# A change to a kernel

A Trainium2 kernel in raw Bass. Each change is traced through the code before it is run; then its result is given, and at the end why.

## The inputs

The reference program's inputs, by name, type and shape:

~~~text
x: float32 [6250, 256]
src: int32 [100000]
dst: int32 [100000]
edge_type_16: int32 [100000]
L0_gnn_relvectors: float32 [16, 256]
L0_gnn_w_ih: float32 [768, 256]
L0_gnn_w_hh: float32 [768, 256]
L0_gnn_b_ih: float32 [768]
L0_gnn_b_hh: float32 [768]
L0_ffn_sW1: float32 [256, 256]
L0_ffn_sb1: float32 [256]
L0_ffn_sW2: float32 [256, 128]
L0_ffn_sb2: float32 [128]
L0_ffn_sW3: float32 [128, 256]
L0_ffn_sb3: float32 [256]
L0_ffn_eW1: float32 [4, 256, 128]
L0_ffn_eb1: float32 [4, 128]
L0_ffn_eW2: float32 [4, 128, 64]
L0_ffn_eb2: float32 [4, 64]
L0_ffn_eW3: float32 [4, 64, 256]
L0_ffn_eb3: float32 [4, 256]
L0_ffn_gW: float32 [256, 4]
L0_ffn_gb: float32 [4]
L1_gnn_W: float32 [256, 256]
L1_gnn_b: float32 [256]
L1_ffn_Wr: float32 [256, 8]
L1_ffn_br: float32 [8]
L1_ffn_ln_g: float32 [8, 256]
L1_ffn_ln_b: float32 [8, 256]
L1_ffn_W1: float32 [8, 256, 1024]
L1_ffn_b1: float32 [8, 1024]
L1_ffn_W2: float32 [8, 1024, 256]
L1_ffn_b2: float32 [8, 256]
~~~

## The kernel

This version passes the check below. Parts that the changes do not touch are left out, as marked.

~~~python
from contextlib import ExitStack
import concourse.bass as bass
# ... lines 3 to 8 stand in the diff
AX = mybir.AxisListType.X
ds = bass.ds
P = 128
N = 6250
D = 256
C = D // P
NE = 100000
RELS = 16
NT = (N + P - 1) // P
NPAD = NT * P
GW = 4
GROUPS = NT // GW
W = GW * P
EP, EJ = 112, 7
CHUNKS = EP * EJ
U = 4
M = 4
MH = 8
KCOLS = CHUNKS + U
PARTS = 3
BIG = float(1 << 20)
EPS = 1e-5
H = 1024
HC = H // P
E0 = 4
E1 = 8
TT = 256
SUB = TT // P
CAP = NPAD + TT
RW = D + 1
CREDIT = 1
LOOP = "the loop's bounds and the edge windows keep it inside"
def program(nc, a, out):
    assert NT == GROUPS * GW + 1 and EP * EJ * P >= NE
    def narrow(value, low, high):
        return nc.s_assert_within(value, low, high, skip_runtime_bounds_check_because=LOOP)
    with ExitStack() as ctx:
        def sem(name):
            return ctx.enter_context(nc.semaphore(name))
        def sb(name, shape, dt, where=None):
            return (where or ctx).enter_context(nc.sbuf_tensor(name, shape, dt))
        bank = [ctx.enter_context(nc.psum_tensor(f"bank{i}", [P, 512], F32)) for i in range(8)]
        table1 = nc.dram_tensor("table1", (NPAD, PARTS * D), BF16).ap()
        table2 = nc.dram_tensor("table2", (NPAD, PARTS * D), BF16).ap()
        routed = nc.dram_tensor("routed", (E1 * CAP, RW), F32).ap()
        results = nc.dram_tensor("results", (2 * NPAD + TT, D), F32).ap()
# ... lines 55 to 57 left out
        ones = sb("ones", [P, P], F32)
        eps = sb("eps", [P, 1], F32)
        zeros = sb("zeros", [P, W], F32)
        inv_deg = sb("inv_deg", [P, NT], F32)
        row_wt = sb("row_wt", [P, NT * 2], F32)
        place = sb("place", [P, NT * 2], I32)
        filler = sb("filler", [P, SUB, RW], F32)
        lists = sb("lists", [1, 3 * E1 + 1], I32)
        ts_idx = sb("ts_idx", [P, GW, E1], F32)
        def x_cols(first, count):
            return x_res[:, ds(first * D, count * D)]
# ... lines 69 to 71 left out
        srcT = sb("srcT", [P, KCOLS], I32, graph)
        windows = sb("windows", [1, 3 * NT], I32, graph)
        rounds = sb("rounds", [1, NT + 1], I32, graph)
        early = sb("early", [1, NT], I32, graph)
        tbase = sb("tbase", [P, NT], F32, graph)
        iota_row = sb("iota_row", [P, P], BF16, graph)
        zlhs = zeros[:, 0:P // 2].bitcast(BF16)
        zrhs = zeros[:, 0:2 * D // 2].bitcast(BF16)
# ... lines 80 to 82 left out
        idx = sb("idx", [P, M * U], I32, graph)
# ... lines 84 to 100 left out
        def settled(eng):
            eng.sem_inc(waits_passed, 1)
        class Chain:
            def __init__(self, eng, name, per):
                self.eng, self.sem, self.per = eng, sem(name), per
            def begin(self, round_):
                base = round_ * self.per
                self.base, self.n = base if isinstance(base, int) else self.eng.snap(base), 0
            def link(self, instruction):
                self.n += 1
                instruction.then_inc(self.sem, 1)
                self.eng.wait_ge(self.sem, self.base + self.n)
            def end(self):
                assert self.n <= self.per, self.n
                if self.n < self.per:
                    self.eng.sem_inc(self.sem, self.per - self.n)
        def first_window(g):
            return 0 if isinstance(g, int) and g == 0 else g * GW - (GW - 1)
        def ln_stats(dve, chain, var_ready, std_ready, g, w, w0):
            settled(dve)
# ... lines 121 to 123 left out
            settled(dve)
# ... lines 125 to 129 left out
        def ln_apply(w0, w):
            for i in range(w):
                last = nc.vector.tensor_scalar(h4[:, i, :], x_cols(w0 + i, 1), mean_var[:, i, 0:1],
                                               rstd[:, i:i + 1], ALU.subtract, ALU.mult)
            return last
        def ln_sqrt(act, var_ready, std_ready, g, w):
            act.wait_ge(var_ready, g + 1)
            nc.scalar.activation(stdev[:, 0:w], mean_var[:, 0:w, 1], ACT.Sqrt,
                                 bias=eps[:, 0:1]).then_inc(std_ready, 1)
# ... lines 139 to 166 left out
        edge_i = [sb(f"edge_i{n}", [P, EJ * P], I32, setup) for n in range(3)]
        edge_f = [sb(f"edge_f{n}", [P, EJ * P], F32, setup) for n in range(3)]
        iw = [sb(f"iw{n}", [P, n_], I32, setup) for n, n_ in enumerate((P, NT, NT * EJ, EJ, GW * E1))]
# ... lines 170 to 177 left out
        coli = sb("coli", [64, 2], I32, setup)
# ... lines 179 to 202 left out
        with nc.Block() as block:
            @block.sync
            def _(sp):
# ... lines 206 to 210 left out
                for n, name in enumerate(("dst", "src", "edge_type_16")):
# ... lines 212 to 218 left out
                sp.sem_inc(s_left, CREDIT)
                def store(g, w):
                    sp.wait_ge(s_lo, CREDIT + 2 * g + (2 if w > 1 else 1))
                    sp.dma_start(table1[ds(g * W, w * P), :].rearrange("(t p) d -> p t d", p=P),
                                 part[:, 0:w, :]).then_inc(s_out, 16)
                    sp.wait_ge(s_out, 16 * g + 16)
                    sp.sem_inc(s_left, 1)
                with sp.Fori(0, GROUPS) as g:
                    store(g, GW)
                store(GROUPS, 1)
            @block.gpsimd
            def _(pool):
# ... lines 231 to 236 left out
                nc.gpsimd.memset(filler[:, :, :], 0.0).then_inc(filler_clear, 1)
                pool.wait_ge(filler_clear, 1)
                nc.gpsimd.iota(filler[:, :, D:RW].bitcast(I32), pattern=[[1, SUB], [1, 1]], base=2 * NPAD,
                               channel_multiplier=SUB)
                nc.gpsimd.memset(ident[:, :], 0.0).then_inc(consts_ready, 1)
                nc.gpsimd.memset(ones[:, :], 1.0).then_inc(consts_ready, 1)
                nc.gpsimd.memset(zeros[:, :], 0.0).then_inc(consts_ready, 1)
# ... lines 244 to 247 left out
                nc.gpsimd.affine_select(out=ustrict[:, :], in_=ones[:, :], compare_op=ALU.is_gt, fill=0.0,
                                        base=0, pattern=[[1, P]], channel_multiplier=-1).then_inc(consts_ready, 1)
            @block.scalar
            def _(act):
                n = 0
                def load(dst, src):
                    nonlocal n
                    n += 1
                    act.dma_start(dst, src, allow_slow_non_contiguous=True).then_inc(loads_done, 16)
# ... lines 257 to 280 left out
                weights["loads"] = n
                def group(g, w):
                    ln_sqrt(act, s_var, s_std, g, w)
                    for half in range((w + 1) // 2):
# ... lines 285 to 287 left out
                        act.wait_ge(s_left, g + CREDIT)
                        nc.scalar.activation(part[:, lo:lo + k, 0:D], h4[:, lo:lo + k, :],
                                             ACT.Copy).then_inc(s_hi, 1)
                    for half in range((w + 1) // 2):
# ... lines 292 to 294 left out
                        nc.scalar.activation(part[:, lo:lo + k, D:2 * D], rest[:, half, 0:k, :],
                                             ACT.Copy).then_inc(s_mid, 1)
                    for half in range((w + 1) // 2):
# ... lines 298 to 300 left out
                        nc.scalar.activation(part[:, lo:lo + k, 2 * D:3 * D], rest[:, half, 0:k, :],
                                             ACT.Copy).then_inc(s_lo, 1)
                act.wait_ge(consts_ready, 4)
                act.sem_inc(s_mid, CREDIT)
                act.sem_inc(s_lo, CREDIT)
                with act.Fori(0, GROUPS) as g:
# ... lines 307 to 310 left out
            def _(dve):
                chain = Chain(dve, "setup_chain", 64)
                chain.begin(0)
# ... lines 314 to 325 left out
                nc.vector.tensor_scalar(kmb[:, :], iw[3][:, :], BIG, None, ALU.subtract)
# ... lines 327 to 338 left out
                low = bmm[0:EP, 1, :].unsqueeze(1).to_broadcast([EP, NT, EJ])
                nc.vector.tensor_tensor(ov[0:EP], top, wlow[0:EP], ALU.is_ge)
                chain.link(nc.vector.scalar_tensor_tensor(ov2[0:EP], wlow[0:EP], float(P), low, ALU.add, ALU.is_gt))
# ... lines 342 to 348 left out
                for n in range(3):
                    dst = (dstT, srcT, typeT)[n]
                    view = dst[:, 0:CHUNKS].rearrange("p (k j) -> p j k", j=EJ)
# ... lines 352 to 362 left out
                chain.link(nc.vector.tensor_scalar(col[0:NT, 4:5], col[0:NT, 2:3], 1.0, None, ALU.subtract))
                chain.link(nc.vector.tensor_tensor(col[0:NT, 5:6], col[0:NT, 3:4], col[0:NT, 4:5], ALU.min))
                chain.link(nc.vector.tensor_tensor(col[0:NT, 6:7], col[0:NT, 2:3], col[0:NT, 5:6], ALU.subtract))
# ... lines 366 to 382 left out
                for n, (dst, blocks) in enumerate(((wihT, 6), (whhT, 6), (gcnT, 2))):
                    for c in range(C):
                        for j0 in range(0, blocks, 4):
# ... lines 386 to 388 left out
                            nc.vector.tensor_copy(dst[:, c, j0 * P:(j0 + k) * P],
                                                  bank[(turned - 1) % 6][:, 0:k * P]).then_inc(raw_copied, 1)
                dve.wait_ge(loads_done, 16 * weights["loads"])
                chain.link(nc.vector.tensor_tensor(brz[:, :], bih[:, 0:4], bhh[:, 0:4], ALU.add))
                chain.end()
                chain = Chain(dve, "table1_chain", 4)
                dve.wait_ge(x_loaded, 16)
                dve.wait_ge(x_tail_loaded, 16)
                def group(g, w):
                    chain.begin(g)
                    ln_stats(dve, chain, s_var, s_std, g, w, g * GW)
                    nc.vector.tensor_copy(ln_mean[:, ds(g * GW, w)], mean_var[:, 0:w, 0])
                    nc.vector.tensor_copy(ln_rstd[:, ds(g * GW, w)], rstd[:, 0:w])
                    dve.wait_ge(s_mid, CREDIT + 2 * g)
                    ln_apply(g * GW, w).then_inc(s_h, 1)
                    dve.wait_ge(s_h, g + 1)
                    for half in range((w + 1) // 2):
                        k, lo = min(2, w - 2 * half), 2 * half
                        dve.wait_ge(s_hi, 2 * g + half + 1)
                        dve.wait_ge(s_lo, CREDIT + 2 * g)
                        nc.vector.tensor_tensor(rest[:, half, 0:k, :], h4[:, lo:lo + k, :],
                                                part[:, lo:lo + k, 0:D], ALU.subtract).then_inc(s_r1, 1)
                    for half in range((w + 1) // 2):
                        k, lo = min(2, w - 2 * half), 2 * half
                        dve.wait_ge(s_mid, CREDIT + 2 * g + half + 1)
                        nc.vector.tensor_tensor(rest[:, half, 0:k, :], rest[:, half, 0:k, :],
                                                part[:, lo:lo + k, D:2 * D], ALU.subtract).then_inc(s_r2, 1)
# ... lines 416 to 420 left out
            def _(pe):
# ... lines 422 to 441 left out
                pe.wait_ge(loads_done, 16 * weights["loads"])
# ... lines 443 to 466 left out
        def window_values(eng, t):
            first = eng.value_load(windows[0:1, ds(t, 1)], min_val=0, max_val=CHUNKS - 1)
# ... lines 469 to 473 left out
        def sp_indices(sp, q):
            def block_indices(n, k):
                slot = ring(sp, n, M)
                sp.wait_ge(q.rows_ready, n + 1)
                sp.dma_start(idx[:, ds(slot, U)], srcT[:, ds(k, U)],
                             allow_slow_non_contiguous=True).then_inc(q.idx_landed, 16)
                sp.wait_ge(q.idx_landed, n * 16 + 16)
                settled(sp)
            with sp.Fori(0, NT) as t:
                first, blocks, before = window_values(sp, t)
# ... lines 484 to 488 left out
        def pool_begin(pool, q, column):
            pool.sem_inc(q.rows_ready, M - 1)
            pool.dma_start(spare[:, column:column + 1], zeros[:, 0:1],
                           allow_slow_non_contiguous=True).then_inc(q.landed[M - 1], 16)
        def pool_rounds(pool, q, r0, r1):
            with pool.Fori(r0, r1) as r:
                for m in range(M):
# ... lines 496 to 507 left out
                    pool.sem_inc(q.rows_ready, 1)
        def pool_end(pool, q, r):
            pool.wait_ge(q.landed[M - 1], r * (16 * U) + 16)
            pool.sem_inc(q.rows_ready, 1)
        def rounds_value(eng, t, low):
            return eng.value_load(rounds[0:1, ds(t, 1)], min_val=low, max_val=NT * CHUNKS // (U * M) + 1)
        def dve_onehots(dve, q, t, late):
            first, blocks, before = window_values(dve, t)
# ... lines 516 to 537 left out
        def pe_window(pe, q, t, acc):
            first, blocks, before = window_values(pe, t)
            wide, low = acc
# ... lines 541 to 543 left out
            with pe.Fori(0, blocks) as j:
# ... lines 545 to 548 left out
                for s in range(U):
                    at, hot_at = ds(narrow(slot + s, 0, M * U - 1), 1), ds(narrow(hot_slot + s, 0, MH * U - 1), 1)
# ... lines 551 to 624 left out
        def pe_d1(pe, g, w):
# ... lines 626 to 635 left out
            pe.wait_ge(S["hi_done"], CREDIT + 2 * g)
            pe.wait_ge(S["r1_done"], CREDIT + 2 * g)
# ... lines 638 to 683 left out
        def pe_d3(pe, g, w):
# ... lines 685 to 708 left out
            for pair in range(2):
                pe.wait_ge(S["l1_act"], 6 * g + 4 + 2 * pair)
# ... lines 711 to 715 left out
        def pe_d4(pe, g, w):
# ... lines 717 to 726 left out
            for half, lo, k in halves(w):
                for i in range(lo, lo + k):
                    acc = bank[3 + half][:, (i - lo) * D:(i - lo + 1) * D]
# ... lines 730 to 734 left out
            for half, lo, k in halves(w):
                for i in range(lo, lo + k):
                    acc = bank[3 + half][:, (i - lo) * D:(i - lo + 1) * D]
# ... lines 738 to 741 left out
        def pe_d5(pe, g, w):
            turn(g, w, 1, 5, "h2_ready", "h2T_ps", pe)
            pe.wait_ge(S["h2T_sb"], g + 1)
            for half, lo, k in halves(w):
                for i in range(lo, lo + k):
                    o = slice((i - lo) * D, (i - lo + 1) * D)
# ... lines 748 to 750 left out
                    last = nc.tensor.matmul(bank[3 + half][:, o], ones[0:1, :], gcn_b[:, :], start=False, stop=True)
                last.then_inc(S["xt_ps"], per_half(w))
        def act_d1(act, g, w):
            n = w * P
            act.wait_ge(S["hT_ps"], g + 1)
            for c in range(C):
                last = nc.scalar.activation(hT[:, c, 0:n], bank[c][:, 0:n], ACT.Copy)
            last.then_inc(S["hT_sb"], 1)
            act.wait_ge(S["ct_ps"], g + 1)
            nc.scalar.activation(ctT[:, 0:n], bank[2][0:RELS, 0:n], ACT.Copy).then_inc(S["ct_sb"], 1)
            for c in range(C):
                b_r, b_z = ((2, 5), (0, 1))[c]
                act.wait_ge(S["r_ps"], 2 * g + c + 1)
                nc.scalar.activation(rT[:, c, 0:n], bank[b_r][:, 0:n], ACT.Sigmoid,
                                     bias=brz[:, c:c + 1]).then_inc(S["r_act"], 1)
                act.wait_ge(S["z_ps"], 2 * g + c + 1)
                nc.scalar.activation(zT[:, c, 0:n], bank[b_z][:, 0:n], ACT.Sigmoid,
                                     bias=brz[:, 2 + c:3 + c]).then_inc(S["z_act"], 1)
            for c in range(C):
                act.wait_ge(S["t2_done"], 2 * g + c + 1)
                nc.scalar.activation(nT[:, c, 0:n], tT[:, c, 0:n], ACT.Tanh,
                                     bias=bih[:, 4 + c:5 + c]).then_inc(S["n_act"], 1)
        def act_d2(act, g, w):
            ln_sqrt(act, S["x1_var"], S["x1_std"], g, w)
        def act_turned(act, g, w, b0, b1, done_ps, done_sb, credit=0):
            act.wait_ge(S[done_ps], credit + g + 1)
            for c, b in enumerate((b0, b1)):
                last = nc.scalar.activation(t0[:, c, 0:w * P], bank[b][:, 0:w * P], ACT.Copy)
            last.then_inc(S[done_sb], 1)
        def act_d3(act, g, w):
            n = w * P
            act_turned(act, g, w, 0, 3, "h1T_ps", "h1T_sb")
            for j, b in enumerate(L1_BANKS):
                act.wait_ge(S["l1_ps"], 6 * g + j + 1)
                nc.scalar.activation(a1T[:, j, 0:n], bank[b][:, 0:n], ACT.Relu,
                                     bias=b_l1[:, j:j + 1]).then_inc(S["l1_act"], 1)
            for j, b in enumerate(L2_BANKS):
                act.wait_ge(S["l2_ps"], 3 * g + j + 1)
                nc.scalar.activation(a2T[:, j, 0:n], bank[b][:, 0:n], ACT.Relu,
                                     bias=b_l2[:, j:j + 1]).then_inc(S["l2_act"], 1)
# ... lines 791 to 794 left out
        def act_d4(act, g, w):
            n = w * P
            act.wait_ge(S["gT_ps"], g + 1)
            nc.scalar.activation(gT[:, 0:n], bank[2][0:E0 + 1, 0:n], ACT.Copy).then_inc(S["gT_sb"], 1)
            ln_sqrt(act, S["x2_var"], S["x2_std"], g, w)
        def act_d5(act, g, w):
            act_turned(act, g, w, 1, 5, "h2T_ps", "h2T_sb", CREDIT)
            act.wait_ge(S["table2_out"], 16 * g + 16)
            for half, lo, k in halves(w):
                act.wait_ge(S["xt_ps"], 2 * g + half + 1)
                nc.scalar.activation(part[:, lo:lo + k, 0:D],
                                     bank[3 + half][:, 0:k * D].rearrange("p (t d) -> p t d", d=D),
                                     ACT.Copy).then_inc(S["hi_done"], per_half(w))
            for half, lo, k in halves(w):
                act.wait_ge(S["r1_done"], CREDIT + 2 * g + half + 1)
                nc.scalar.activation(part[:, lo:lo + k, D:2 * D], rest[:, half, 0:k, :],
                                     ACT.Copy).then_inc(S["mid_done"], per_half(w))
            for half, lo, k in halves(w):
                act.wait_ge(S["r2_done"], 2 * g + half + 1)
                nc.scalar.activation(part[:, lo:lo + k, 2 * D:3 * D], rest[:, half, 0:k, :],
                                     ACT.Copy).then_inc(S["lo_done"], per_half(w))
            act.wait_ge(S["lo_done"], CREDIT + 2 * g + 2)
            act.dma_start(table2[ds(first_window(g) * P, w * P), :].rearrange("(t p) d -> p t d", p=P),
                          part[:, 0:w, :]).then_inc(S["table2_out"], 16)
        def normalised(dve, g, w):
            dve.wait_ge(S["h2T_ps"], CREDIT + g)
            for i in range(w):
                t = first_window(g) + i
                last = nc.vector.tensor_scalar(h4[:, i, :], x_cols(t, 1), ln_mean[:, ds(t, 1)], ln_rstd[:, ds(t, 1)],
                                               ALU.subtract, ALU.mult)
            last.then_inc(S["h4_ready"], 1)
        def dve_d1(dve, chain, g, w):
            n = w * P
            chain.begin(g)
# ... lines 829 to 831 left out
            nc.vector.reciprocal(inv_deg[:, ds(first_window(g), w)], deg[:, 0:w])
# ... lines 833 to 846 left out
            for c in range(C):
                dve.wait_ge(S["n_act"], 2 * g + c + 1)
                chain.link(nc.vector.tensor_tensor(tT[:, c, 0:n], hT[:, c, 0:n], nT[:, c, 0:n], ALU.subtract))
                chain.link(nc.vector.tensor_tensor(tT[:, c, 0:n], tT[:, c, 0:n], zT[:, c, 0:n], ALU.mult))
                nc.vector.tensor_tensor(nT[:, c, 0:n], nT[:, c, 0:n], tT[:, c, 0:n], ALU.add).then_inc(S["hnew"], 1)
        def dve_d2(dve, chain, g, w):
            dve.wait_ge(S["back_ps"], g + 1)
            for half, lo, k in halves(w):
                xs = x_cols(first_window(g) + lo, k)
                last = nc.vector.tensor_tensor(xs, xs, bank[3 + half][:, 0:k * D], ALU.add)
# ... lines 857 to 859 left out
        def dve_d3(dve, chain, g, w):
# ... lines 861 to 865 left out
            nc.vector.tensor_tensor(f0["m"][:, 0:w], m2, m1, ALU.subtract).then_inc(S["mm_ready"], 1)
# ... lines 867 to 876 left out
            dve.sem_inc(S["gates_ready"], 1)
        def dve_d4(dve, chain, g, w):
            dve.wait_ge(S["l2_act"], 3 * g + 3)
            for pair, b in enumerate((1, 5)):
                dve.wait_ge(S["spread_ps"], 2 * g + pair + 1)
                hidden = a2T[:, 1 + pair, 0:w * P]
                nc.vector.tensor_tensor(hidden, hidden, bank[b][:, 0:w * P], ALU.mult).then_inc(S["gated"], 1)
            for half, lo, k in halves(w):
                dve.wait_ge(S["l3_ps"], 2 * g + half + 1)
                xs = x_cols(first_window(g) + lo, k)
                last = nc.vector.tensor_tensor(xs, xs, bank[3 + half][:, 0:k * D], ALU.add)
# ... lines 888 to 890 left out
        def dve_d5(dve, chain, g, w):
            if not (isinstance(g, int) and g == GROUPS):
                normalised(dve, g + 1, GW)
            for half, lo, k in halves(w):
                dve.wait_ge(S["hi_done"], CREDIT + 2 * g + half + 1)
                dve.wait_ge(S["lo_done"], CREDIT + 2 * g)
                nc.vector.tensor_tensor(rest[:, half, 0:k, :], bank[3 + half][:, 0:k * D].rearrange("p (t d) -> p t d", d=D),
                                        part[:, lo:lo + k, 0:D], ALU.subtract).then_inc(S["r1_done"], per_half(w))
            for half, lo, k in halves(w):
                dve.wait_ge(S["mid_done"], 2 * g + half + 1)
                nc.vector.tensor_tensor(rest[:, half, 0:k, :], rest[:, half, 0:k, :],
                                        part[:, lo:lo + k, D:2 * D], ALU.subtract).then_inc(S["r2_done"], per_half(w))
            chain.end()
        sum_chain = [None, None]
        def evacuate1(dve, g, i):
            t = first_window(g) + i
            sums = sum_chain[0]
            sums.begin(t)
            wide, low = BANKS1[i] if not (isinstance(t, int) and t == 0) else BANKS1[GW - 1]
# ... lines 910 to 912 left out
            sums.link(nc.vector.tensor_copy(red4[:, i, :], low[:, 0:D + RELS]))
# ... lines 914 to 919 left out
        def run_graph(gather, steps, eng):
# ... lines 921 to 925 left out
            with eng.Fori(2, GROUPS + 1) as g:
# ... lines 927 to 932 left out
        def dve_gather(dve, q, evacuate):
            def gather(g, i):
# ... lines 935 to 940 left out
                else:
                    with dve.If(t + 1 < NT):
                        dve_onehots(dve, q, narrow(t + 1, 0, NT - 1), False)
                evacuate(dve, g, i)
            return gather
        with nc.Block() as block:
# ... lines 947 to 953 left out
            def _(pe):
                pe.sem_inc(q1.used, MH)
                pe.sem_inc(S["h2T_ps"], CREDIT)
# ... lines 957 to 959 left out
            def _(act):
                act.sem_inc(S["hi_done"], CREDIT)
                act.sem_inc(S["lo_done"], CREDIT)
                act.dma_start(spare[:, 1:2], zeros[:, 0:1], allow_slow_non_contiguous=True).then_inc(S["table2_out"], 16)
# ... lines 964 to 967 left out
            def _(dve):
                chain = Chain(dve, "layer0_chain", 64)
                sum_chain[0] = Chain(dve, "g1_sum_chain", 2)
                dve.sem_inc(S["r1_done"], CREDIT)
# ... lines 972 to 984 left out
        pos = sb("pos", [P, 2 * GW], I32, graph)
        xr = sb("xr", [P, GW, 2, RW], F32, graph)
        q2 = Gather("g2", table2, False)
        names = ("var std xn_ready xnT_ps xnT_sb logit_ps lg_ready ex_ready chosen_ready rank_ps pos_ready "
                 "scattered").split()
        R = {n: sem("r_" + n) for n in names}
        def pe_e1(pe, g, w):
# ... lines 992 to 999 left out
            for i in range(w):
                o = slice(i * E1, (i + 1) * E1)
# ... lines 1002 to 1004 left out
                last = nc.tensor.matmul(bank[2][:, o], ones[0:1, :], br[:, :], start=False, stop=True,
                                        skip_group_check=True)
            last.then_inc(R["logit_ps"], 1)
        def pe_e2(pe, g, w):
# ... lines 1009 to 1011 left out
            nc.tensor.matmul(bank[2][:, W // 2:W // 2 + w * E1], ones[:, :], flat, start=True, stop=True).then_inc(R["rank_ps"], 1)
        def act_e1(act, g, w):
            n = w * P
            act.wait_ge(R["xnT_ps"], g + 1)
            for c in range(C):
                last = nc.scalar.activation(t0[:, c, 0:n], bank[c][:, 0:n], ACT.Copy)
# ... lines 1018 to 1020 left out
        def dve_e1(dve, chain, g, w):
            chain.begin(g)
# ... lines 1023 to 1025 left out
            for i in range(w):
                t = first_window(g) + i
                for s_ in range(2):
                    nc.vector.tensor_scalar(xr[:, i, s_, 0:D], x_cols(t, 1), mean_var[:, i, 0:1], rstd[:, i:i + 1],
                                            ALU.subtract, ALU.mult)
            last = nc.vector.tensor_copy(xr[:, 0:w, :, D:RW].bitcast(I32),
                                         place[:, ds(first_window(g) * 2, w * 2)].rearrange("p (t s a) -> p t s a", s=2, a=1))
            last.then_inc(R["xn_ready"], 1)
        def dve_e2(dve, chain, g, w):
# ... lines 1035 to 1041 left out
            wts = row_wt[:, ds(first_window(g) * 2, w * 2)].rearrange("p (t s) -> p t s", s=2)
# ... lines 1043 to 1061 left out
        def evacuate2(dve, g, i):
            t = first_window(g) + i
            sums = sum_chain[1]
            sums.begin(t)
            wide, low = BANKS2[i] if not (isinstance(t, int) and t == 0) else BANKS2[GW - 1]
# ... lines 1067 to 1069 left out
            sums.link(nc.vector.tensor_copy(window_sum[:, :], low[:, 0:D]))
# ... lines 1071 to 1073 left out
            xs = x_cols(t, 1)
            nc.vector.scalar_tensor_tensor(xs, window_sum[:, :], inv_deg[:, ds(t, 1)], xs,
                                           ALU.mult, ALU.add).then_inc(q2.evacuated, 1)
        def scatter(pool, g, w):
            pool.wait_ge(R["pos_ready"], g + 1)
            settled(pool)
            for i in range(w):
                for s_ in range(2):
                    nc.gpsimd.indirect_dma_start(
                        out=routed, out_offset=bass.IndirectOffsetOnAxis(pos[:, 2 * i + s_:2 * i + s_ + 1], axis=0),
# ... lines 1084 to 1086 left out
        with nc.Block() as block:
            @block.gpsimd
            def _(pool):
                pool.dma_start(spare[:, 3:4], zeros[:, 0:1], allow_slow_non_contiguous=True).then_inc(R["scattered"], 16)
                pool_begin(pool, q2, 2)
                pool_rounds(pool, q2, 0, rounds_value(pool, 1, 1))
                def rounds_between(t0_, t1):
                    r0, r1 = rounds_value(pool, t0_, 1), rounds_value(pool, t1, 1)
                    with pool.If(r1 > r0):
                        pool_rounds(pool, q2, r0, r1)
                def group(g, w):
                    t = first_window(g)
                    rounds_between(t, t + GW)
                    scatter(pool, g - 1, w)
                group(1, 1)
                with pool.Fori(2, GROUPS + 1) as g:
                    group(g, GW)
                pool_end(pool, q2, rounds_value(pool, NT, 1))
                scatter(pool, GROUPS, GW)
                pool.wait_ge(R["scattered"], 16 * 2 * NT + 16)
            @block.sync
            def _(sp):
                sp_indices(sp, q2)
            @block.tensor
            def _(pe):
                pe.sem_inc(q2.used, MH)
                steps = [nothing, lambda g, w: pe_e1(pe, g, w), lambda g, w: pe_e2(pe, g, w), nothing, nothing]
                run_graph(lambda g, i: pe_windows(pe, q2, g, i, BANKS2), steps, pe)
            @block.scalar
            def _(act):
                run_graph(lambda g, i: None, [lambda g, w: ln_sqrt(act, R["var"], R["std"], g, w), lambda g, w: act_e1(act, g, w),
                                              nothing, nothing, nothing], act)
            @block.vector
            def _(dve):
                start = Chain(dve, "count_chain", 32)
                start.begin(0)
                start.link(nc.vector.tensor_scalar(region[:, :], ts_idx[:, 0, :], float(CAP), None, ALU.mult))
                start.link(nc.vector.tensor_copy(count[:, :], region[:, :]))
                chain = Chain(dve, "layer1_chain", 64)
                sum_chain[1] = Chain(dve, "g2_sum_chain", 3)
                run_graph(dve_gather(dve, q2, evacuate2),
                          [lambda g, w, f=f: f(dve, chain, g, w) for f in (dve_e1, dve_e2, dve_e3)] + [nothing, nothing], dve)
                rows_i, tiles_i = lists[0:1, 0:E1], lists[0:1, E1:2 * E1]
                start.link(nc.vector.tensor_tensor(rows_i, count[0:1, :], region[0:1, :], ALU.subtract))
                start.link(nc.vector.tensor_scalar(tiles_i, rows_i, float(TT - 1), float(TT), ALU.add, ALU.max))
                start.link(nc.vector.tensor_single_scalar(tiles_i, tiles_i, TT.bit_length() - 1, ALU.arith_shift_right))
                start.link(nc.vector.memset(lists[0:1, 2 * E1:2 * E1 + 1], 0))
                for e in range(E1):
                    start.link(nc.vector.tensor_tensor(lists[0:1, 2 * E1 + e + 1:2 * E1 + e + 2],
                                                       lists[0:1, 2 * E1 + e:2 * E1 + e + 1],
# ... lines 1137 to 1166 stand in the diff
                with sp.Fori(0, E1) as e:
                    rows_ = sp.value_load(lists[0:1, ds(e, 1)], min_val=0, max_val=NPAD)
                    at = narrow(rows_ + e * CAP, 0, E1 * CAP - TT)
                    sp.dma_start(routed[ds(at, TT), :].rearrange("(p s) d -> p s d", p=P),
# ... lines 1171 to 1290 stand in the diff
        y_landed = [sem(f"y_landed{b}") for b in range(2)]
        c_half, c_used, c_out = (sem("c_" + n) for n in ("half", "used", "out"))
        def all_groups(eng, body):
            with eng.Fori(0, GROUPS // 2) as pair:
                for b in range(2):
                    body(pair * 2 + b, b, pair, GW)
            body(GROUPS, 0, GROUPS // 2, 1)
        assert GROUPS % 2 == 0
        with nc.Block() as block:
            @block.scalar
            def _(act):
                def load(g, b, pair, w):
                    act.wait_ge(c_used, g * GW + GW)
                    act.dma_start(y[b][:, 0:w, :],
                                  results[ds(g * (2 * W), w * 2 * P), :].rearrange("(t p s) d -> p t (s d)", p=P, s=2)
                                  ).then_inc(y_landed[b], 16)
                all_groups(act, load)
            @block.vector
            def _(dve):
                dve.sem_inc(c_used, 2 * GW)
                def group(g, b, pair, w):
                    dve.wait_ge(y_landed[b], pair * 16 + 16)
                    for s in range(2):
                        for i in range(w):
                            t = g * GW + i
                            if s == 1 and i == 0:
                                dve.wait_ge(c_half, g + 1)
                            last = nc.vector.scalar_tensor_tensor(
                                x_cols(t, 1), y[b][:, i, s * D:(s + 1) * D], row_wt[:, ds(t * 2 + s, 1)], x_cols(t, 1),
                                ALU.mult, ALU.add)
                            if s == 1:
                                last.then_inc(c_used, 1)
                        if s == 0:
                            last.then_inc(c_half, 1)
                all_groups(dve, group)
            @block.sync
            def _(sp):
                with sp.Fori(0, GROUPS) as g:
                    sp.wait_ge(c_used, g * GW + 3 * GW)
                    sp.dma_start(out[ds(g * W, W), :].rearrange("(t p) d -> p t d", p=P),
                                 x_cols(g * GW, GW).rearrange("p (t d) -> p t d", d=D)).then_inc(c_out, 16)
# ... lines 1332 to 1334 left out
_INS = ["x", "src", "dst", "edge_type_16", "L0_gnn_relvectors", "L0_gnn_w_ih", "L0_gnn_w_hh", "L0_gnn_b_ih",
# ... lines 1336 to 1338 left out
        "L1_ffn_W1", "L1_ffn_b1", "L1_ffn_W2", "L1_ffn_b2"]
# ... lines 1340 to 1354 left out
~~~

## The check

Each version is built for the chip and then run in the instruction-level simulator with its race detector on. The run must end, and the outputs must be finite and agree with the reference within bounds. A version can fail by a data race, a semaphore race, a deadlock, NaN or inf, wrong values, a read of memory that it has not written, or a refusal by the build. The simulator fills memory that was never written with NaN and refuses most reads of bytes that still belong to an earlier tile.

## Change 1, to the kernel above

~~~diff
--- before.py
+++ after.py
@@ -3,6 +3,7 @@
 from concourse import mybir
 F32 = mybir.dt.float32
 BF16 = mybir.dt.bfloat16
+FR = mybir.dt.float32r
 I32 = mybir.dt.int32
 ALU = mybir.AluOpType
 ACT = mybir.ActivationFunctionType
@@ -1137,30 +1138,44 @@
                                                        lists[0:1, E1 + e:E1 + e + 1], ALU.add))
         graph.close()
         ffn = ctx.enter_context(ExitStack())
-        W1 = [sb(f"W1_{b}", [P, C, H], F32, ffn) for b in range(2)]
-        W2 = [sb(f"W2_{b}", [P, HC, D], F32, ffn) for b in range(2)]
+        W1 = sb("W1", [P, C, H], F32, ffn)
+        W2 = sb("W2", [P, HC, D], F32, ffn)
+        W1_high, W1_low = ([sb(f"W1_{n}{b}", [P, C, H], FR, ffn) for b in range(2)] for n in ("high", "low"))
+        W2_high, W2_low = ([sb(f"W2_{n}{b}", [P, HC, D], FR, ffn) for b in range(2)] for n in ("high", "low"))
+        b2 = sb("b2", [1, D], F32, ffn)
+        b2_high, b2_low = ([sb(f"b2_{n}{b}", [1, D], FR, ffn) for b in range(2)] for n in ("high", "low"))
         b1 = [sb(f"b1_{b}", [P, HC], F32, ffn) for b in range(2)]
-        b2 = [sb(f"b2_{b}", [1, D], F32, ffn) for b in range(2)]
         lng = [sb(f"lng_{b}", [P, 2 * C], F32, ffn) for b in range(2)]
+        one_row = sb("one_row", [1, P], FR, ffn)
         xs = sb("xs", [P, SUB, RW], F32, ffn)
         to = sb("to", [P, SUB], I32, ffn)
-        xeT = sb("xeT", [P, C, TT], F32, ffn)
-        hidT = sb("hidT", [P, HC, TT], F32, ffn)
+        to_next = sb("to_next", [P, SUB], I32, ffn)
+        xe = sb("xe", [P, C, TT], F32, ffn)
+        xe_high, xe_low = (sb(f"xe_{n}", [P, C, TT], FR, ffn) for n in ("high", "low"))
+        hid = sb("hid", [P, HC, TT], F32, ffn)
+        hid_high, hid_low = (sb(f"hid_{n}", [P, HC, TT], FR, ffn) for n in ("high", "low"))
         ys = sb("ys", [P, SUB, D], F32, ffn)
-        w_loaded = [sem(f"w_loaded{b}") for b in range(2)]
-        names = "tail_done to_ready xs_loaded xs_turned xeT_ready g1_ps gelu_done y_ps y_ready y_out expert_done".split()
+        names = ("tail_done raw_loaded small_loaded weights_ready one_ready xs_loaded xs_turned xs_read xe_high "
+                 "xe_ready g1_ps gelu_done hid_high hid_ready y_ps y_ready y_out expert_done").split()
         X = {n: sem("x_" + n) for n in names}
-        WLOADS = 6
-        def expert_tiles(eng, body, before_expert=None):
+        SMALL = 4
+        PAIRS = HC // 2
+        def expert_tiles(eng, body, before_expert=None, after_expert=None):
             with eng.Fori(0, E1 // 2) as pair:
                 for b in range(2):
                     e = pair * 2 + b
                     if before_expert:
-                        before_expert(b, e)
+                        before_expert(b, e, pair)
                     tiles = eng.value_load(lists[0:1, ds(e + E1, 1)], min_val=1, max_val=NPAD // TT + 1)
                     first = eng.value_load(lists[0:1, ds(e + 2 * E1, 1)], min_val=0, max_val=E1 * (NPAD // TT + 1))
                     with eng.Fori(0, tiles) as j:
                         body(b, e, j, eng.snap(first + j))
+                    if after_expert:
+                        after_expert()
+        def all_tiles(eng):
+            return eng.value_load(lists[0:1, 3 * E1:3 * E1 + 1], min_val=E1, max_val=E1 * (NPAD // TT + 1))
+        def weights_ready(eng):
+            return lambda b, e, pair: eng.wait_ge(X["weights_ready"], e + 1)
         with nc.Block() as block:
             @block.sync
             def _(sp):
@@ -1171,120 +1186,182 @@
                                  filler[:, :, :]).then_inc(X["tail_done"], 16)
                 sp.wait_ge(X["tail_done"], 16 * E1)
                 def load(b, e, j, n):
+                    at = narrow(sp.snap(e * CAP + j * TT), 0, E1 * CAP - TT)
                     sp.wait_ge(X["xs_turned"], n + CREDIT)
-                    sp.wait_ge(X["to_ready"], n + CREDIT)
-                    at = narrow(e * CAP + j * TT, 0, E1 * CAP - TT)
+                    sp.wait_ge(X["xs_read"], n + CREDIT)
                     sp.dma_start(xs[:, :, :],
                                  routed[ds(at, TT), :].rearrange("(p s) d -> p s d", p=P)).then_inc(X["xs_loaded"], 16)
                 expert_tiles(sp, load)
+                n = all_tiles(sp)
+                sp.wait_ge(X["xs_turned"], n + CREDIT)
+                sp.wait_ge(X["xs_read"], n + CREDIT)
+                sp.dma_start(xs[:, :, :], routed[0:TT, :].rearrange("(p s) d -> p s d", p=P)).then_inc(X["xs_loaded"], 16)
+                sp.wait_ge(X["xs_loaded"], n * 16 + 16)
+                settled(sp)
             @block.gpsimd
             def _(pool):
-                def load_expert(b, e):
-                    loads = ((W1[b][:, :, :], a["L1_ffn_W1"][ds(e, 1), :, :].rearrange("a (c p) h -> p (a c) h", p=P)),
-                             (W2[b][:, :, :], a["L1_ffn_W2"][ds(e, 1), :, :].rearrange("a (c p) h -> p (a c) h", p=P)),
-                             (b1[b][:, :], a["L1_ffn_b1"][ds(e, 1), :].rearrange("a (c p) -> p (a c)", p=P)),
-                             (b2[b][:, :], a["L1_ffn_b2"][ds(e, 1), :]),
+                def load_raw(e):
+                    pool.dma_start(W1[:, :, :], a["L1_ffn_W1"][ds(e, 1), :, :].rearrange("a (c p) h -> p (a c) h", p=P)
+                                   ).then_inc(X["raw_loaded"], 16)
+                    pool.dma_start(W2[:, :, :], a["L1_ffn_W2"][ds(e, 1), :, :].rearrange("a (c p) h -> p (a c) h", p=P)
+                                   ).then_inc(X["raw_loaded"], 16)
+                def split(b, e, chain):
+                    small = ((b1[b][:, :], a["L1_ffn_b1"][ds(e, 1), :].rearrange("a (c p) -> p (a c)", p=P)),
+                             (b2[:, :], a["L1_ffn_b2"][ds(e, 1), :]),
                              (lng[b][:, 0:C], a["L1_ffn_ln_g"][ds(e, 1), :].rearrange("a (c p) -> p (a c)", p=P)),
                              (lng[b][:, C:2 * C], a["L1_ffn_ln_b"][ds(e, 1), :].rearrange("a (c p) -> p (a c)", p=P)))
-                    assert len(loads) == WLOADS
-                    for dst, src in loads:
-                        pool.dma_start(dst, src, allow_slow_non_contiguous=True).then_inc(w_loaded[b], 16)
-                load_expert(0, 0)
-                load_expert(1, 1)
+                    assert len(small) == SMALL
+                    for dst, src in small:
+                        pool.dma_start(dst, src, allow_slow_non_contiguous=True).then_inc(X["small_loaded"], 16)
+                    chain.begin(e)
+                    pool.wait_ge(X["raw_loaded"], e * 32 + 32)
+                    settled(pool)
+                    nc.gpsimd.tensor_copy(W1_high[b][:, :, :], W1[:, :, :])
+                    chain.link(nc.gpsimd.tensor_copy(W2_high[b][:, :, :], W2[:, :, :]))
+                    nc.gpsimd.tensor_tensor(W1_low[b][:, :, :], W1[:, :, :], W1_high[b][:, :, :].bitcast(F32), ALU.subtract)
+                    chain.link(nc.gpsimd.tensor_tensor(W2_low[b][:, :, :], W2[:, :, :], W2_high[b][:, :, :].bitcast(F32),
+                                                       ALU.subtract))
+                    pool.wait_ge(X["small_loaded"], e * (16 * SMALL) + 16 * SMALL)
+                    settled(pool)
+                    chain.link(nc.gpsimd.tensor_copy(b2_high[b][:, :], b2[:, :]))
+                    chain.link(nc.gpsimd.tensor_tensor(b2_low[b][:, :], b2[:, :], b2_high[b][:, :].bitcast(F32), ALU.subtract))
+                    pool.sem_inc(X["weights_ready"], 1)
+                chain = Chain(pool, "split_chain", 4)
+                nc.gpsimd.tensor_copy(one_row[:, :], ones[0:1, :]).then_inc(X["one_ready"], 1)
+                load_raw(0)
+                split(0, 0, chain)
+                load_raw(1)
                 for s in range(SUB):
                     pool.dma_start(results[2 * NPAD + s * P:2 * NPAD + (s + 1) * P, :],
                                    filler[:, s, 0:D]).then_inc(X["y_out"], 16)
-                def next_expert(b, e):
+                def next_expert(b, e, pair):
                     pool.wait_ge(X["expert_done"], e + CREDIT)
                     settled(pool)
                     if b == 0:
-                        with pool.If(e > 0):
-                            load_expert(1, narrow(e + 1, 1, E1 - 1))
+                        split(1, narrow(e + 1, 1, E1 - 1), chain)
+                        with pool.If(pair < E1 // 2 - 1):
+                            load_raw(narrow(e + 2, 2, E1 - 1))
                     else:
-                        with pool.If(e < E1 - 1):
-                            load_expert(0, narrow(e + 1, 1, E1 - 1))
+                        with pool.If(pair < E1 // 2 - 1):
+                            split(0, narrow(e + 1, 1, E1 - 1), chain)
+                            load_raw(narrow(e + 2, 2, E1 - 1))
                 def store(b, e, j, n):
                     for s in range(SUB):
-                        pool.wait_ge(X["y_ready"], CREDIT + SUB * n + s + 1)
+                        pool.wait_ge(X["y_ready"], n * SUB + s + 1)
                         settled(pool)
                         nc.gpsimd.indirect_dma_start(
                             out=results, out_offset=bass.IndirectOffsetOnAxis(to[:, s:s + 1], axis=0),
                             in_=ys[:, s, :], in_offset=None).then_inc(X["y_out"], 16)
                 expert_tiles(pool, store, next_expert)
-                tiles = pool.value_load(lists[0:1, 3 * E1:3 * E1 + 1], min_val=E1, max_val=E1 * (NPAD // TT + 1))
-                pool.wait_ge(X["y_out"], tiles * (16 * SUB) + 16 * SUB)
+                n = all_tiles(pool)
+                store(0, 0, 0, n)
+                pool.wait_ge(X["y_out"], n * (16 * SUB) + 2 * 16 * SUB)
             @block.tensor
             def _(pe):
-                def weights_here(b, e):
-                    pe.wait_ge(w_loaded[b], (e - b) * (8 * WLOADS) + 16 * WLOADS)
-                def tile(b, e, j, n):
+                def turn_tile(n):
                     pe.wait_ge(X["xs_loaded"], n * 16 + 16)
-                    pe.wait_ge(X["xeT_ready"], n + CREDIT)
                     for c in range(C):
                         for s in range(SUB):
                             o = c * TT + s * P
                             last = nc.tensor.transpose(bank[0][:, o:o + P], xs[:, s, c * P:(c + 1) * P],
                                                        ident[:, :])
                     last.then_inc(X["xs_turned"], 1)
-                    pe.wait_ge(X["xeT_ready"], CREDIT + n + 1)
+                def halves_product(acc, weights_, moving, start, stop):
+                    w_high, w_low = weights_
+                    m_high, m_low = moving
+                    nc.tensor.matmul(acc, w_high, m_high, start=start, stop=False)
+                    nc.tensor.matmul(acc, w_high, m_low, start=False, stop=False)
+                    return nc.tensor.matmul(acc, w_low, m_high, start=False, stop=stop)
+                def tile(b, e, j, n):
+                    pe.wait_ge(X["xe_ready"], n + 1)
                     for hc in range(HC):
                         if hc % 2 == 0:
                             pe.wait_ge(X["gelu_done"], n * HC + hc + 2)
                         o = (hc % 2) * TT
                         for c in range(C):
-                            last = nc.tensor.matmul(bank[1 + hc // 2][:, o:o + TT], W1[b][:, c, hc * P:(hc + 1) * P],
-                                                    xeT[:, c, :], start=c == 0, stop=c == C - 1)
+                            block_ = slice(hc * P, (hc + 1) * P)
+                            last = halves_product(bank[1 + hc // 2][:, o:o + TT],
+                                                  (W1_high[b][:, c, block_], W1_low[b][:, c, block_]),
+                                                  (xe_high[:, c, :], xe_low[:, c, :]), c == 0, c == C - 1)
                         if hc % 2 == 1:
                             last.then_inc(X["g1_ps"], 1)
+                    turn_tile(n + 1)
+                    pe.wait_ge(X["y_ready"], n * SUB + SUB)
                     for s in range(SUB):
-                        pe.wait_ge(X["y_ready"], n * SUB + s + CREDIT)
-                        for hc in range(HC):
-                            if s == 0:
-                                pe.wait_ge(X["gelu_done"], n * HC + HC + hc + 1)
-                            nc.tensor.matmul(bank[5 + s][:, 0:D], hidT[:, hc, s * P:(s + 1) * P], W2[b][:, hc, :],
-                                             start=hc == 0, stop=False)
-                        nc.tensor.matmul(bank[5 + s][:, 0:D], ones[0:1, :], b2[b][:, :], start=False,
-                                         stop=True).then_inc(X["y_ps"], 1)
+                        for b2_half in (b2_high, b2_low):
+                            nc.tensor.matmul(bank[5 + s][:, 0:D], one_row[:, :], b2_half[b][:, :],
+                                             start=b2_half is b2_high, stop=False)
+                    for hc in range(HC):
+                        if hc % 2 == 0:
+                            pe.wait_ge(X["hid_ready"], n * PAIRS + hc // 2 + 1)
+                        for s in range(SUB):
+                            tokens = slice(s * P, (s + 1) * P)
+                            last = halves_product(bank[5 + s][:, 0:D], (hid_high[:, hc, tokens], hid_low[:, hc, tokens]),
+                                                  (W2_high[b][:, hc, :], W2_low[b][:, hc, :]), False, hc == HC - 1)
+                    last.then_inc(X["y_ps"], 1)
+                def expert_end():
+                    nc.tensor.matmul(bank[7][:, 0:P], zeros[:, 0:P], zeros[:, 0:P], start=True,
+                                     stop=True).then_inc(X["expert_done"], 1)
+                for s in range(SUB):
+                    last = nc.tensor.matmul(bank[5 + s][:, 0:D], zeros[:, 0:P], zeros[:, 0:D], start=True, stop=True)
+                last.then_inc(X["y_ps"], 1)
                 pe.sem_inc(X["xs_turned"], CREDIT)
                 pe.sem_inc(X["expert_done"], CREDIT)
-                with pe.Fori(0, E1 // 2) as pair:
-                    for b in range(2):
-                        e = pair * 2 + b
-                        weights_here(b, e)
-                        tiles = pe.value_load(lists[0:1, ds(e + E1, 1)], min_val=1, max_val=NPAD // TT + 1)
-                        first = pe.value_load(lists[0:1, ds(e + 2 * E1, 1)], min_val=0, max_val=E1 * (NPAD // TT + 1))
-                        with pe.Fori(0, tiles) as j:
-                            tile(b, e, j, pe.snap(first + j))
-                        nc.tensor.matmul(bank[7][:, 0:P], zeros[:, 0:P], zeros[:, 0:P], start=True,
-                                         stop=True).then_inc(X["expert_done"], 1)
+                pe.wait_ge(X["one_ready"], 1)
+                turn_tile(0)
+                expert_tiles(pe, tile, weights_ready(pe), expert_end)
             @block.scalar
             def _(act):
                 act.sem_inc(X["gelu_done"], HC)
                 def tile(b, e, j, n):
-                    for hc in range(HC):
-                        if hc % 2 == 0:
-                            act.wait_ge(X["g1_ps"], n * (HC // 2) + hc // 2 + 1)
-                        o = (hc % 2) * TT
-                        nc.scalar.activation(hidT[:, hc, :], bank[1 + hc // 2][:, o:o + TT], ACT.Gelu,
-                                             bias=b1[b][:, hc:hc + 1]).then_inc(X["gelu_done"], 1)
-                expert_tiles(act, tile, lambda b, e: act.wait_ge(w_loaded[b], (e - b) * (8 * WLOADS) + 16 * WLOADS))
+                    for pair in range(PAIRS):
+                        act.wait_ge(X["g1_ps"], n * PAIRS + pair + 1)
+                        for hc in (2 * pair, 2 * pair + 1):
+                            o = (hc % 2) * TT
+                            nc.scalar.activation(hid[:, hc, :], bank[1 + pair][:, o:o + TT], ACT.Gelu,
+                                                 bias=b1[b][:, hc:hc + 1]).then_inc(X["gelu_done"], 1)
+                        act.wait_ge(X["gelu_done"], n * HC + HC + 2 * pair + 2)
+                        both = slice(2 * pair, 2 * pair + 2)
+                        nc.scalar.activation(hid_high[:, both, :], hid[:, both, :], ACT.Copy).then_inc(X["hid_high"], 1)
+                expert_tiles(act, tile, weights_ready(act))
             @block.vector
             def _(dve):
+                chain = Chain(dve, "tile_chain", 2)
+                def leave(n):
+                    dve.wait_ge(X["y_out"], n * (16 * SUB) + 16 * SUB)
+                    chain.begin(n)
+                    chain.link(nc.vector.tensor_copy(to[:, :], to_next[:, :]))
+                def results_out(n):
+                    dve.wait_ge(X["y_ps"], n + 1)
+                    for s in range(SUB):
+                        nc.vector.tensor_copy(ys[:, s, :], bank[5 + s][:, 0:D]).then_inc(X["y_ready"], 1)
                 def tile(b, e, j, n):
                     dve.wait_ge(X["xs_turned"], CREDIT + n + 1)
                     for c in range(C):
-                        last = nc.vector.tensor_scalar(xeT[:, c, :], bank[0][:, c * TT:(c + 1) * TT], lng[b][:, c:c + 1],
+                        last = nc.vector.tensor_scalar(xe[:, c, :], bank[0][:, c * TT:(c + 1) * TT], lng[b][:, c:c + 1],
                                                        lng[b][:, C + c:C + c + 1], ALU.mult, ALU.add)
-                    last.then_inc(X["xeT_ready"], 1)
-                    dve.wait_ge(X["y_out"], n * (16 * SUB) + 16 * SUB)
+                    last.then_inc(X["xe_high"], 1)
+                    dve.wait_ge(X["xe_high"], 2 * n + 1)
+                    nc.vector.tensor_copy(xe_high[:, :, :], xe[:, :, :]).then_inc(X["xe_high"], 1)
+                    dve.wait_ge(X["xe_high"], 2 * n + 2)
+                    nc.vector.tensor_tensor(xe_low[:, :, :], xe[:, :, :], xe_high[:, :, :].bitcast(F32),
+                                            ALU.subtract).then_inc(X["xe_ready"], 1)
+                    leave(n)
                     dve.wait_ge(X["xs_loaded"], n * 16 + 16)
-                    nc.vector.tensor_copy(to[:, :], xs[:, :, D].bitcast(I32)).then_inc(X["to_ready"], 1)
-                    for s in range(SUB):
-                        dve.wait_ge(X["y_ps"], n * 2 + s + 1)
-                        nc.vector.tensor_copy(ys[:, s, :], bank[5 + s][:, 0:D]).then_inc(X["y_ready"], 1)
-                for name in ("xeT_ready", "to_ready", "y_ready"):
-                    dve.sem_inc(X[name], CREDIT)
-                expert_tiles(dve, tile, lambda b, e: dve.wait_ge(w_loaded[b], (e - b) * (8 * WLOADS) + 16 * WLOADS))
+                    nc.vector.tensor_copy(to_next[:, :], xs[:, :, D].bitcast(I32)).then_inc(X["xs_read"], 1)
+                    dve.wait_ge(X["xs_read"], CREDIT + n + 1)
+                    results_out(n)
+                    for pair in range(PAIRS):
+                        dve.wait_ge(X["hid_high"], n * PAIRS + pair + 1)
+                        both = slice(2 * pair, 2 * pair + 2)
+                        nc.vector.tensor_tensor(hid_low[:, both, :], hid[:, both, :], hid_high[:, both, :].bitcast(F32),
+                                                ALU.subtract).then_inc(X["hid_ready"], 1)
+                nc.vector.tensor_copy(to_next[:, :], filler[:, :, D].bitcast(I32)).then_inc(X["xs_read"], CREDIT)
+                dve.wait_ge(X["xs_read"], CREDIT)
+                expert_tiles(dve, tile, weights_ready(dve))
+                n = all_tiles(dve)
+                leave(n)
+                results_out(n)
         ffn.close()
         comb = ctx.enter_context(ExitStack())
         y = [sb(f"y{b}", [P, GW, 2 * D], F32, comb) for b in range(2)]
~~~

### Trace

1. The diff in order.
   - Header: the new name `FR` (float32r).
   - Allocations: `W1`, `W2` and `b2` become single raw fp32 buffers. New are the FR pairs `W1_high/low`, `W2_high/low`, `b2_high/low`, `xe_high/low`, `hid_high/low`, plus `one_row` and `to_next`. The X semaphores are renamed.
   - Helpers: `expert_tiles` gains `pair` and `after_expert`; `all_tiles` and `weights_ready` are new.
   - Sync: `load` waits on `xs_turned` and `xs_read`, and one extra load follows the loop.
   - Pool: raw loads, `split` with `Chain(pool, "split_chain", 4)`, and one extra `store`.
   - PE: `turn_tile` runs one tile ahead, three products replace each product with W1 or W2, b2 goes first, and banks 5 and 6 are zeroed up front.
   - ACT: Gelu into `hid`, then a copy to `hid_high`.
   - DVE: split of `xe`, `leave` with `Chain(dve, "tile_chain", 2)`, delayed `results_out`, and `hid_low`.

2. Space. Raw W1 and W2 take 8 KiB each. The eight FR weight buffers take 64 KiB, the three `hid` buffers 24 KiB, the three `xe` buffers 6 KiB and the five `b2` rows 5 KiB. With `xs` and `ys` the pool comes to about 120 KiB. `x_cols` covers 49*256*4 = 50,176 bytes. The Trainium skill gives about 208 KiB usable per partition, so tens of KiB remain, and the graph pool is closed first. No overflow shows.

3. Does a Pool operand break an engine rule? `split` reads and writes SBUF only, and the skill's ban concerns Pool on PSUM. Every operand of a three-product call is FR. `one_row` and `b2_half` are both FR, and the zero and transpose matmuls stay fp32. The skill does not state the builder's float32r rules in full; no printed line conflicts.

4. PSUM groups. In bank `1 + hc // 2` the even half finishes its six matmuls, with stop at c = 1, before the odd half starts in the same bank. A later clear of the bits does no harm to a finished sum. Banks 5 and 6 each open once with `start=b2_half is b2_high` and stay separate while `s` alternates. All accumulation is sound.

5. Sync and PE look-ahead. `turn_tile(0)` raises `xs_turned` from 1 to 2. Load n waits `n + CREDIT`: load 1 needs 2 on `xs_turned` and 2 on `xs_read`, the latter from the filler copy (1) plus DVE tile 0. PE tile 0 calls `turn_tile(1)`, which waits `xs_loaded` at 32. DVE tile 0 reads `xs` without needing that turn, so no cycle appears. After N tiles the extra load waits N + 1 on each, which the tile loop supplies.

6. Bank 0 and `xe` reuse. `turn_tile(n + 1)` follows `pe.wait_ge(X["xe_ready"], n + 1)`, so DVE has read bank 0. DVE overwrites `xe_high` for n + 1 only after `xs_turned` reaches n + 3, incremented by transposes behind tile n's first-layer matmuls. The skill says matmuls complete in program order, so that reuse is ordered.

7. Hidden halves. ACT tile 0 pair 0 waits `gelu_done` at 8 + 2 = 10: credit 8 plus two. DVE waits `hid_high` at `n * PAIRS + pair + 1`, and PE waits `hid_ready` likewise. For tile 1, ACT needs `g1_ps` 5, which PE gives only after tile 0's second layer was issued, behind `hid_ready` 4. The counts agree.

8. Weights on Pool. `split(0, 0, chain)` makes four links, with waits 1, 2, 3, 4. `split(1, 1)` has base 4 and waits 5 to 8; a middle one, e = 4, has base 16 and reaches 20. Links equal `per` = 4, so no `end` is needed there. Raw loads total 32 per expert against `e * 32 + 32`; small loads 64 against `e * 64 + 64`. Experts 2 to 7 are loaded at e = 0 to 5, and buffer b is refilled only after `expert_done` for its previous user. This closes.

9. Delayed results. The zero matmuls give `y_ps` 1, so `results_out(0)` sends zeros to filler rows. Pool `store` 0 then adds 32 to `y_out`, on top of 32 from the filler rows. `leave(1)` waits `y_out` at 64, which is met. The final Pool wait is 32N + 64, equal to 32 + 32(N + 1).

10. The DVE chain. `chain = Chain(dve, "tile_chain", 2)` sets `per` = 2, while `leave` does `chain.begin(n)` and a single `chain.link(...)`. Is the missing increment supplied anywhere? `begin` computes `base = round_ * self.per`; `link` adds 1 to the semaphore and waits `self.base + self.n`.
    - n = 0: base 0, the semaphore becomes 1, the wait is for 1. Met.
    - n = 1: base 2, the semaphore becomes 2, the wait is for 3. Not met.
    - n = 2 would have 3 against 5, and the gap only grows.
    
    The padding sits in `end`: `self.eng.sem_inc(self.sem, self.per - self.n)`. The new DVE block is printed whole and has no `chain.end()`. `xe` uses `X["xe_high"]` and `hid_low` uses `X["hid_ready"]`, so neither links into this chain. The semaphore is created under its own name, and no other line increments it.

11. Is tile 1 certain to be reached? `lists` gives every expert at least one tile (`min_val=1`), and E1 = 8, so N is at least 8. DVE therefore calls `leave(1)` on every run. It blocks there before the `xs_read` copy of tile 1 and before `results_out(1)`. PE tile 1 then stops in `turn_tile(2)`, because load 2 lacks `xs_read` 3. Pool `store` 1 stops on `y_ready`, and ACT stops on later `g1_ps`. Nothing releases DVE.

12. Weighing. The other hand-overs balance, and no data race or unwritten read shows on the path before tile 1. A builder objection to some float32r operand remains possible but is not supported by a printed line. The one-link, stride-two chain is certain on every schedule. The forecast is that the run halts in the second expert tile, with DVE waiting for 3 on a semaphore that stands at 2.

Verdict before the run: it deadlocks (chance of passing: 3 in 100).

### Result

The version deadlocked.

~~~text
DeadlockException: Deadlock detected!
simulate(): machine quiescent with 15 timeline(s) still parked — deadlock:
  Core 0: DVE waits for an instruction of its own.
  The program has branches, so an instruction said to be still to come may never run.
  Core 0: DVE is stuck at I-11963 (FusedRegOps, just before kernel.py:1351): tile_chain (Sem236) is 2 and must be >= 3. DVE I-10639 (TensorCopy, kernel.py:1333) adds 1 on each pass of its loop, and DVE is stuck in that loop at I-11963; 2 more instructions would add to it.
  Core 0: PE is stuck at I-10124 (Matmult, kernel.py:1266): x_xs_loaded (Sem222) is 32 and must be >= 48. SP I-9615 (DMACopy, kernel.py:1192) adds 16 on each pass of its loop, and SP is stuck in that loop at I-11888; 2 more instructions would add to it.
  Core 0: PL is stuck 
~~~

## Trying a fix

Step 10 found this fault. The message's `tile_chain` at 2, needing 3, is the second `leave`: `Chain(dve, "tile_chain", 2)` makes its base 2 after one link per round. PE's 32 against 48 on `x_xs_loaded` follows from that stop.

~~~diff
--- before.py
+++ after.py
@@ -1327,5 +1327,5 @@
             @block.vector
             def _(dve):
-                chain = Chain(dve, "tile_chain", 2)
+                chain = Chain(dve, "tile_chain", 1)
                 def leave(n):
                     dve.wait_ge(X["y_out"], n * (16 * SUB) + 16 * SUB)
~~~

With a stride of 1, `leave(n)` has base n, raises the semaphore to n + 1 and waits for n + 1, in the loop and in the closing call alike. `split_chain` makes four links for its stride of 4, so it needs no change. Tiles from the second on now run for the first time, so a race in buffer reuse or a value fault could appear; the printed hand-overs balance, which makes a pass likely. Chance of passing: 88 in 100.

The patched version passed the check.

The run confirms the stride of 1 through every tile and the closing `leave(n)`, in the simulator; the patched version was not run on a chip. The patch cures the fault and gives up nothing. A `chain.end()` after the link in `leave`, with the stride kept at 2, would balance the count too. "Tiles from the second on now run for the first time" is too wide: DVE had already split tile 1's `xe` before it stopped in `leave(1)`.

## Why change 1 failed

The deciding rule comes from the code of `Chain`: `begin` assumes `per` increments in each earlier round, so a round that a later round follows must make that many links or call `end()`. No tile chain stood here before the change; `to_ready` and `xeT_ready` ordered the tile by counts of their own. A chip would hang too (not run): the Trainium skill's page on debugging hangs lists unsatisfiable semaphore waits as a usual cause.

The trace in hindsight. Step 10 decided it, and step 11 named the waits that follow from it on the other engines. Both hold.

The pool sum of about 120 KiB, the four links of `split_chain` and the `y_out` totals recount correctly.

Step 3 left the builder's float32r rules open. The first run already showed that the kernel was built and simulated as far as tile 1, so the build accepts those operands. The pass of the patched version supports the weight, PSUM and look-ahead hand-overs of steps 4 to 9 in the simulator. The trace named no second fault, and the patched version showed none.

To carry over. When a change adds a counter helper with a fixed stride per round, count the increments one round really makes and look for the padding call. Run round 1 as well as round 0, because base 0 hides a stride that is too large.
